# A change to a kernel

A Trainium2 kernel in raw Bass. Each change is traced through the code before it is run; then its result is given, and at the end why.

## The inputs

From the reference program:

~~~python
kernel_name = 'mk_macaron_d1_jaxref_r4_4d23a0'
_drawn_inputs = setup_inputs
def setup_inputs(seed: int=0):
    np.random.seed(seed)
    _w = jnp.asarray
    def _L0_attn_setup():
        import jax, jax.numpy as jnp
        import numpy as np
        EPS = 1e-08
        key = jax.random.key(seed)
        k0, k1, k2, k3 = jax.random.split(key, 4)
        B, S, D = (8, 512, 256)
        scale = 1.0 / np.sqrt(D)
        x = jax.random.normal(k0, (B, S, D), dtype=jnp.float32)
        Wq = jax.random.normal(k1, (D, D), dtype=jnp.float32) * scale
        Wk = jax.random.normal(k2, (D, D), dtype=jnp.float32) * scale
        Wv = jax.random.normal(k3, (D, D), dtype=jnp.float32) * scale
        return {'x': x, 'Wq': Wq, 'Wk': Wk, 'Wv': Wv}
    _L0_attn_in = _L0_attn_setup()
    def _L0_ffn_setup():
        import jax, jax.numpy as jnp
        import numpy as np
        D_MODEL = 256
        H_SHARED = 512
        H_ROUTED = 256
        N_EXPERTS = 8
        TOP_K = 2
        key = jax.random.key(seed)
        ks = jax.random.split(key, 8)
        B, T = (2, 512)
        sc_d = 1.0 / np.sqrt(D_MODEL)
        sc_hs = 1.0 / np.sqrt(H_SHARED)
        sc_hr = 1.0 / np.sqrt(H_ROUTED)
        return {'x': jax.random.normal(ks[0], (B, T, D_MODEL), dtype=jnp.float32), 'router_w': jax.random.normal(ks[1], (N_EXPERTS, D_MODEL), dtype=jnp.float32) * sc_d, 'router_bias': jnp.zeros((N_EXPERTS,), dtype=jnp.float32), 'sw1': jax.random.normal(ks[2], (D_MODEL, H_SHARED), dtype=jnp.float32) * sc_d, 'sw3': jax.random.normal(ks[3], (D_MODEL, H_SHARED), dtype=jnp.float32) * sc_d, 'sw2': jax.random.normal(ks[4], (H_SHARED, D_MODEL), dtype=jnp.float32) * sc_hs, 'ew1': jax.random.normal(ks[5], (N_EXPERTS, D_MODEL, H_ROUTED), dtype=jnp.float32) * sc_d, 'ew2': jax.random.normal(ks[6], (N_EXPERTS, H_ROUTED, D_MODEL), dtype=jnp.float32) * sc_hr}
    _L0_ffn_in = _L0_ffn_setup()
    _d = {'L0_attn_x': _L0_attn_in['x'], 'L0_attn_Wq': _L0_attn_in['Wq'], 'L0_attn_Wk': _L0_attn_in['Wk'], 'L0_attn_Wv': _L0_attn_in['Wv'], 'L0_ffn_router_w': _L0_ffn_in['router_w'], 'L0_ffn_router_bias': _L0_ffn_in['router_bias'], 'L0_ffn_sw1': _L0_ffn_in['sw1'], 'L0_ffn_sw3': _L0_ffn_in['sw3'], 'L0_ffn_sw2': _L0_ffn_in['sw2'], 'L0_ffn_ew1': _L0_ffn_in['ew1'], 'L0_ffn_ew2': _L0_ffn_in['ew2']}
    _x0 = _d['L0_attn_x']
    _d['L0_attn_x'] = jax.random.normal(jax.random.fold_in(jax.random.key(seed), 1), (8, 1024, 256), dtype=_x0.dtype)
    del _x0
    return _d
def setup_inputs(seed=0):
    import zlib
    import numpy as np
    out = dict(_drawn_inputs(seed))
    spreads = {'L0_ffn_router_bias': (0.0, 0.1)}
    factors = {}
    for name, (base, spread) in spreads.items():
        noise = np.random.default_rng([zlib.crc32(name.encode()), seed]).standard_normal(out[name].shape)
        drawn = base * np.exp(spread * noise) if base else spread * noise
        out[name] = jnp.asarray(drawn.astype(out[name].dtype))
    for name, factor in factors.items():
        out[name] = (out[name] * factor).astype(out[name].dtype)
    return out
~~~

## The kernel

This version passes the check below. Parts that the changes do not touch are left out, as marked.

~~~python
from contextlib import ExitStack
import numpy as np
import concourse.bass as bass
from concourse import mybir
F32 = mybir.dt.float32
F32R = mybir.dt.float32r
BF16 = mybir.dt.bfloat16
I32 = mybir.dt.int32
ALU = mybir.AluOpType
ACT = mybir.ActivationFunctionType
AX = mybir.AxisListType
P = 128
B, S, D = 8, 1024, 256
TOKENS = B * S
TILES = TOKENS // P
J = 4
CH = TILES // J
N = J * P
KD = D // P
FS = 512
M = FS // P
E, TOPK = 8, 2
HR = 256
BR = 2 * P
CAP = TOKENS + BR
ROW = D + 8
PAIRS = (TOPK * TOKENS + E * (BR - 1)) // BR
SPARE = E * BR
WAY, LOAD, ADD, SHIFT = 10, 20, 19, 8
EARLY = 12
WEIGHT_BANK = [2, 4, 6]
TURNS = [(PAIRS - i + 3) // 4 for i in range(4)]
LN_EPS, FFT_EPS, GATE_EPS = 1e-5, 1e-8, 1e-9
# ... lines 34 to 40 stand in the diff
    c = np.zeros((P, C_END), np.float32)
    p = np.arange(P)
    c[:, C_ID:C_ID + P] = np.eye(P)
# ... lines 44 to 52 left out
    f = np.arange(NF)[None, :].astype(np.float64)
    ang = 2.0 * np.pi * n * f / D
    fwd = np.zeros((D, D), np.float32)
    fwd[:, :NF] = np.cos(ang)
    fwd[:, NF:] = -np.sin(ang)
    fwd[:, NF] = 1.0 - 2.0 * (np.arange(D) % 2)
# ... lines 59 to 62 left out
    tok = (TOPK * (p[:, None] + P * np.arange(TILES)[None, :])).astype(np.float32)
# ... lines 64 to 67 left out
class Tally:
    def __init__(self, eng, sem):
        self.eng, self.sem, self.n, self.reg = eng, sem, 0, 0
    def link(self, ins):
        self.n += 1
        ins.then_inc(self.sem, 1)
    def settle(self):
        self.eng.wait_ge(self.sem, self.reg + self.n)
def run_steps(eng, step, lo, a, b, hi, unroll, tally=None, per_turn=0):
    for s in range(lo, a):
        step(s, s % unroll, s // unroll)
    n0 = tally.n if tally else 0
    with eng.Fori(0, (b - a) // unroll) as i:
        if tally:
            tally.reg = i * per_turn
        for u in range(unroll):
            step(i * unroll + (a + u), (a + u) % unroll, i + a // unroll)
    if tally:
        assert tally.n - n0 == per_turn, (tally.n - n0, per_turn)
        tally.reg = 0
        tally.n = n0 + per_turn * ((b - a) // unroll)
    for s in range(b, hi):
        step(s, s % unroll, s // unroll)
def inside(c, n):
    return not isinstance(c, int) or 0 <= c < n
def atleast(eng, sem, value):
    if not isinstance(value, int) or value > 0:
        eng.wait_ge(sem, value)
def build(nc, x, wq, wk, wv, rw, rb, sw1, sw3, sw2, ew1, ew2, c_main, c_fwd, c_inv, c_tok, c_fill, c_sign, out):
    ctx = ExitStack()
    with ctx:
        def sb(name, shape, dt):
            return ctx.enter_context(nc.sbuf_tensor(name, shape, dt))
        def sem(name):
            return ctx.enter_context(nc.semaphore(name))
        lists = nc.dram_tensor("lists", (E * CAP + SPARE, ROW), F32, kind="Internal").ap()
        results = nc.dram_tensor("results", (2 * TOKENS + 2 * SPARE, D), F32, kind="Internal").ap()
        X = sb("X", [P, TILES, D], F32)
# ... lines 106 to 108 left out
        tok = sb("tok", [P, TILES], F32)
# ... lines 110 to 134 left out
        def place(phase, name, shape, dt, at=None):
            size = int(np.prod(shape[1:])) * (2 if dt == BF16 else 4)
            if at is None:
                at = cursor.get(phase, 0)
# ... lines 139 to 144 left out
        rows = place("a", "rows", [P, 2, J, ROW], F32)
# ... lines 146 to 153 left out
        slots = place("a", "slots", [P, 2, 2, J], I32, where["inc_b"] + 4 * J * E)
# ... lines 155 to 172 left out
        at = [where["xth"] + (6 + i) * 4 * KD * HR for i in range(2)] + [where["sig_t"], where["ul"] + 4 * M * N]
# ... lines 174 to 179 left out
        XN = place("t", "xn", [P, J, D], F32)
# ... lines 181 to 183 left out
        FQ = place("t", "fq", [P, 2, J, D], F32)
        TA = place("t", "ta", [P, J, HM], F32)
        TB = place("t", "tb", [P, J, HM], F32)
        XN_FIRST = [place("t", f"xn{i}", [P, J, D], F32, where["yg"] + 4 * i * J * D) for i in range(2)]
        XAL_FIRST = place("t", "xal_first", [P, KD, N], F32R, where["fq"] + 4 * J * D)
        VT = place("t", "vt", [P, 2, N], F32)
        WI = place("t", "wi", [P, 2, D], F32)
        RB = place("t", "rb", [P, 2 * J, NF + 1], F32)
        YT = [place("b", f"yt{i}", [P, TOPK * D], F32, at[i]) for i in range(4)]
        bank = ctx.enter_context(nc.psum_tensor("bank", [P, 8, 512], F32))
        def apart(eng):
            eng.sem_inc(s_passed, 1)
        s_passed = sem("passed")
        s_const, s_small, s_raw, s_raw_e = sem("const_in"), sem("small_ok"), sem("raw_in"), [sem("raw_e1"), sem("raw_e2")]
        s_whi, s_wlo, s_ehi, s_elo, s_rps = sem("w_hi"), sem("w_lo"), sem("e_hi"), sem("e_lo"), sem("router_w_ps")
        s_spare, s_mat, s_inv, s_mps, s_mhi, s_mlo = sem("spare_rows"), sem("mat_in"), sem("inv_in"), sem("mat_ps"), sem("mat_hi"), sem("mat_lo")
        s_x = [sem("x_in0"), sem("x_in1")]
        s_var, s_rstd = sem("var_ok"), sem("rstd_ok")
        s_xn, s_tps, s_xh, s_xl = sem("xn_ok"), sem("xt_ps"), sem("xt_h"), sem("xt_l")
        s_rt, s_rsig = sem("router_ps"), sem("router_sig")
        s_logit, s_prob, s_mask, s_rank, s_slot = (sem("logits"), sem("prob_ok"), sem("mask_ok"), sem("rank_ps"),
                                                   sem("slots_ok"))
        s_hps, s_sig, s_u, s_uh, s_ul = sem("h_ps"), sem("sig_ok"), sem("u_ok"), sem("u_hi"), sem("u_lo")
        s_ops, s_xout, s_gated = sem("o_ps"), sem("x_out"), sem("gates_ok")
        s_scat = [sem("scattered0"), sem("scattered1")]
        s_ends, s_tcol, s_trow, s_table, s_tail = (sem("ends_ok"), sem("table_col"), sem("table_ps"), sem("table_ok"),
                                                   sem("tail_rows"))
        s_xb = [sem(f"xb_in{i}") for i in range(4)]
        s_bps, s_bh, s_bl, s_mm1, s_gelu = sem("xb_ps"), sem("xb_h"), sem("xb_l"), sem("h1_ps"), sem("gelu_ok")
        s_goal, s_w1h, s_w1l, s_hh, s_hl, s_yps, s_yok = sem("goal_ok"), sem("w1_h"), sem("w1_l"), sem("ht_h"), sem("ht_l"), sem("y_ps"), sem("y_ok")
        s_ysc = [sem(f"y_out{i}") for i in range(4)]
        s_yg, s_comb, s_txn, s_full, s_atp, s_ah, s_al = (sem("yg_in"), sem("combined"), sem("a_xn"), sem("shift_added"),
                                                         sem("a_xt_ps"), sem("a_xt_h"), sem("a_xt_l"))
        s_kps, s_vps, s_qps, s_cps, s_ptp = sem("k_ps"), sem("v_ps"), sem("q_ps"), sem("c_ps"), sem("p_t_ps")
# ... lines 218 to 224 stand in the diff
        s_dve, s_pool = sem("dve_chain"), sem("pool_chain")
        x_d = x.rearrange("b s d -> (b s) d").rearrange("(t p) d -> p t d", p=P)
# ... lines 227 to 231 left out
        def _(sp):
            sp.dma_start(cst[:], c_main).then_inc(s_const, 16)
            sp.dma_start(tok[:], c_tok).then_inc(s_const, 16)
# ... lines 235 to 247 left out
            sp.dma_start(lists[E * CAP:E * CAP + SPARE, :], fill[SPARE:2 * SPARE, :]).then_inc(s_spare, 16)
            def load_x(c, par, half):
                atleast(sp, s_x[par], half * 16)
                sp.dma_start(X[:, bass.ds(c * J, J), :], x_d[:, bass.ds(c * J, J), :]).then_inc(s_x[par], 16)
            run_steps(sp, load_x, 0, 2, CH, CH, 2)
            def phase_b(layer):
                sp.wait_ge(s_ends, layer + 1)
                for e in range(E):
                    end = sp.value_load(table[0:1, 2 * PAIRS + e:2 * PAIRS + e + 1], min_val=e * CAP,
                                        max_val=e * CAP + TOKENS)
                    sp.dma_start(lists[bass.ds(end, BR), :], fill[e * BR:(e + 1) * BR, :]).then_inc(s_tail, 16)
# ... lines 259 to 261 left out
                for h in range(2):
                    sp.wait_ge(s_scat[h], J * 16 * CH * (layer + 1))
# ... lines 264 to 271 left out
                def last_part(n, slot, q):
# ... lines 273 to 278 left out
                    if inside(n - LOAD - 4, tiles):
                        sp.wait_ge(s_fc, n - (LOAD + 3) + EARLY * J * layer)
                        apart(sp)
                        if layer and slot == 3:
                            c = q - (LOAD // 4 + 1)
                            sp.dma_start(out_d[:, bass.ds(c * J, J), :], X[:, bass.ds(c * J, J), :]).then_inc(s_store, 16)
# ... lines 285 to 307 left out
        def _(pool):
            ch = Tally(pool, s_pool)
            def rstd_of(q, count, chunk=None):
# ... lines 311 to 313 left out
                ch.link(pool.tensor_tensor(shift[:, q, :], mv[:, q, :, 0], neg_one[:], ALU.mult))
# ... lines 315 to 317 left out
                if chunk is None:
                    pool.tensor_tensor(shift[:, q, :], shift[:, q, :], rstd[:, q, :], ALU.mult).then_inc(s_rstd, 1)
                else:
                    ch.link(pool.tensor_tensor(shift[:, q, :], shift[:, q, :], rstd[:, q, :], ALU.mult))
                    apart(pool)
                    ch.link(pool.tensor_scalar(plus_1[:, q, :], rstd[:, q, :], 1.0, 1.0, ALU.add, ALU.mult))
                    ch.settle()
                    apart(pool)
                    ch.link(pool.tensor_copy(rstd_1[:, bass.ds(chunk * J, J)], plus_1[:, q, :]))
                    pool.tensor_copy(shift_a[:, bass.ds(chunk * J, J)], shift[:, q, :]).then_inc(s_rstd, 1)
            def steps_a(layer):
                g0, v0 = CH * layer, 2 * CH * layer
                def step(s, par, half):
                    if inside(s + 3, CH):
# ... lines 332 to 354 stand in the diff
                    pool.wait_ge(s_yok, n + (PAIRS * layer + 1))
                    apart(pool)
                    for blk in range(2):
                        pool.indirect_dma_start(
                            out=results,
                            out_offset=bass.IndirectOffsetOnAxis(ap=goal[:, u, blk:blk + 1], axis=0),
                            in_=YB[:, u % 4, blk, :], in_offset=None).then_inc(s_ysc[u % 4], 16)
                    if layer == 0 and isinstance(n, int) and n in (PAIRS - 5, PAIRS - 3):
                        c = (n - (PAIRS - 5)) // 2
# ... lines 364 to 370 stand in the diff
                def power_sum(lo):
                    part = SQ[:, lo:lo + J]
                    return pool.tensor_tensor(part[:, :, 1:NF], part[:, :, 1:NF], part[:, :, NF + 1:], ALU.add)
                if now:
                    pool.wait_ge(s_ksq, s + 1)
                    power_sum(0).then_inc(s_ksum, 1)
                if prev:
                    pool.wait_ge(s_kvd, s)
                    atleast(pool, s_cps, s - 1)
                    if par == 1:
                        ch.link(pool.tensor_tensor(PX[:, 1, :], KV[:, 0, :], KV[:, 1, :], ALU.add))
                        ch.settle()
                        ch.link(pool.tensor_tensor(PX[:, 2, :], PX[:, 1, :], KV[:, 2, :], ALU.add))
                        ch.settle()
                        pool.tensor_tensor(PX[:, 3, :], PX[:, 2, :], KV[:, 3, :], ALU.add).then_inc(s_px, 1)
                    else:
                        ch.link(pool.tensor_tensor(PX[:, 0, :], PX[:, 3, :], KV[:, 0, :], ALU.add))
                        ch.settle()
                        ch.link(pool.tensor_tensor(PX[:, 1, :], PX[:, 0, :], KV[:, 1, :], ALU.add))
                        ch.settle()
                        pool.tensor_tensor(PX[:, 2, :], PX[:, 1, :], KV[:, 2, :], ALU.add).then_inc(s_px, 1)
                if meanwhile:
                    meanwhile()
                if far and not (isinstance(s, int) and s < 0):
                    rstd_of(par, s + (CH + 3), s + 2)
# ... lines 396 to 415 stand in the diff
            def copy(o, i):
                return act.activation(o, i, ACT.Copy)
# ... lines 418 to 424 left out
            def steps_a(layer):
                g0, v0 = CH * layer, 2 * CH * layer
                def sigmoid_gate(s, m):
                    n = s * M + (g0 * M + m)
                    act.wait_ge(s_hps, n + 1)
                    atleast(act, s_ul, n - 1)
                    act.activation(gate_u[:, m % 2, :], bank[:, 2 + 2 * (m % 2), :], ACT.Sigmoid).then_inc(s_sig, 1)
                def high_u(s, m):
                    n = s * M + (g0 * M + m)
                    act.wait_ge(s_u, n + 1)
                    if m == 0:
                        atleast(act, s_ops, s * 2 + 2 * g0)
                    copy(U["h"][:, m, :], gate_u[:, m % 2, :]).then_inc(s_uh, 1)
                def step(s, par, half):
                    now, nxt, far = inside(s, CH), inside(s + 1, CH), inside(s + 2, CH)
                    if now:
                        high_u(s, 0)
                        high_u(s, 1)
                        sigmoid_gate(s, 2)
                    if nxt:
                        act.wait_ge(s_rt, s + (g0 + 2))
                        atleast(act, s_logit, s + (g0 + 1))
                        act.activation(sig_t[:], bank[0:E, 6, :], ACT.Sigmoid).then_inc(s_rsig, 1)
                    if now:
                        high_u(s, 2)
                        sigmoid_gate(s, 3)
                    if nxt:
# ... lines 452 to 457 stand in the diff
                            atleast(act, s_scat[h], s * 64 + 64 * (g0 + 1) if now else 64 * g0)
                        for j in range(J):
                            ins = act.activation(rows[:, par, j, 0:D],
# ... lines 461 to 470 stand in the diff
                        copy(XT["h"][:, par, :, :], bank[:, 0:2, :]).then_inc(s_xh, 1)
                act.wait_ge(s_wlo, 4 + 3 * layer)
# ... lines 473 to 480 left out
            def phase_b(layer):
                p0 = PAIRS * layer
                def rows_high(s, u):
                    act.wait_ge(s_bps, s + (p0 + 3))
                    atleast(act, s_mm1, s + (p0 - 1))
# ... lines 486 to 492 left out
                def step(s, u, q):
# ... lines 494 to 512 left out
                    if layer and inside(s - SHIFT, TILES):
                        if isinstance(s, int) and s == SHIFT:
                            act.wait_ge(s_xout, 4 * CH)
                        xt = X[:, bass.ds(s - SHIFT, 1), :].rearrange("p a d -> p (a d)")
                        act.activation(xt, xt, ACT.Identity,
                                       bias=shift_a[:, bass.ds(s - SHIFT, 1)]).then_inc(s_full, 1)
                act.wait_ge(s_table, layer + 1)
                act.wait_ge(s_hps, M * CH * (layer + 1))
                run_steps(act, step, -2, 12, PAIRS - 11, TILES + SHIFT if layer else PAIRS, 12)
            def normalised(c, par, to):
                for j in range(J):
                    ins = act.activation(to[:, j, :],
                                         X[:, bass.ds(c * J + j, 1), :].rearrange("p a d -> p (a d)"),
                                         ACT.Identity, bias=shift[:, par, j:j + 1],
                                         scale=rstd[:, par, j:j + 1])
                ins.then_inc(s_txn, 1)
            def attention(s, par, half):
                prev, now, nxt, far = inside(s - 1, CH), inside(s, CH), inside(s + 1, CH), inside(s + 2, CH)
                part = slice(0 if now else J, 2 * J if prev else J)
                power, inverse = SQ[:, part, 0:NF + 1], RB[:, part]
                kq_ps = bank[:, 2:4, :].rearrange("p b (j d) -> p (b j) d", j=2)
# ... lines 534 to 539 stand in the diff
                    if now:
                        act.wait_ge(s_ksum, s + 1)
                        atleast(act, s_kvd, s)
                    if prev:
                        act.wait_ge(s_qsum, s)
                        atleast(act, s_p, s - 1)
                    ca.link(act.activation(inverse, power, ACT.Ln, bias=tiny[:, 0:1]))
                if inside(s - 2, CH):
                    act.wait_ge(s_ptp, s - 1)
                    atleast(act, s_aps, s * 2 - 4)
                    copy(VT[:], bank[:, 0:2, :]).then_inc(s_ph, 1)
                if now or prev:
                    ca.settle()
                    ca.link(act.activation(inverse, inverse, ACT.Exp, scale=0.5))
                if now:
                    act.wait_ge(s_qps, s + 1)
                    atleast(act, s_ptp, s - 1)
                    ca.link(copy(FQ[:, par], kq_ps))
                    ca.settle()
                    act.activation(SQ[:, J:], kq_ps, ACT.Square).then_inc(s_qev, 1)
                if nxt:
                    act.wait_ge(s_atp, s + 2)
                    if now:
                        act.wait_ge(s_qps, s + 1)
                    copy(XA["h"][:], bank[:, 0:2, :]).then_inc(s_ah, 1)
                if now or prev:
                    ca.settle()
                    ca.link(act.activation(inverse, inverse, ACT.Ln, bias=fft_eps[:, 0:1]))
                    ca.settle()
                    act.activation(inverse, inverse, ACT.Exp, scale=-1.0).then_inc(s_root, 1)
                if far:
                    act.wait_ge(s_rstd, s + (CH + 3))
                    atleast(act, s_atp, s + 2)
                    normalised(s + 2, par, XN)
# ... lines 574 to 599 left out
            step_a = steps_a(1)
# ... lines 601 to 603 left out
            act.wait_ge(s_aps, 2 * CH)
# ... lines 605 to 607 left out
        def _(pe):
# ... lines 609 to 620 left out
            def steps_a(layer):
                g0 = CH * layer
                def transposes(c, par):
                    g = c + g0
                    if layer and isinstance(c, int) and c == 2:
                        pe.wait_ge(s_aout, 2 * CH)
                    pe.wait_ge(s_xn, g + 1)
# ... lines 628 to 658 left out
                def hidden(c, par, m):
                    n = c * M + (g0 * M + m)
                    atleast(pe, s_u, n - 1)
                    for w, o in ((1, 2 + 2 * (m % 2)), (3, 3 + 2 * (m % 2))):
                        for k in range(KD):
                            ins = three(bank[:, o, :], lambda h: SW[w, h][:, k * FS + m * P:k * FS + (m + 1) * P],
                                        lambda h: XT[h][:, par, k, :], k == 0, k == KD - 1)
                    ins.then_inc(s_hps, 1)
                def down(c, par, half):
                    g = c + g0
                    if half == 0:
                        pe.wait_ge(s_ul, g * M + M)
                        if inside(c + 1, CH):
                            pe.wait_ge(s_rsig, g + 2)
                        atleast(pe, s_xout, g * 2)
                    elif inside(c + 2, CH):
# ... lines 675 to 681 left out
                    ins.then_inc(s_ops, 1)
                def table_rows():
                    pe.wait_ge(s_tcol, layer + 1)
                    for i in range(2):
                        ins = pe.transpose(bank[0:1, 7, 256 + i * PAIRS:256 + (i + 1) * PAIRS], blocks[0:PAIRS, i:i + 1],
                                           ident[0:PAIRS, 0:PAIRS])
# ... lines 688 to 695 stand in the diff
                        hidden(s, par, 3)
                    if isinstance(s, int) and s == CH - 1:
                        table_rows()
                    if nxt:
                        probabilities(s + 1, 1 - par)
                        hidden(s + 1, 1 - par, 0)
                        hidden(s + 1, 1 - par, 1)
                        ranks(s + 1, 1 - par)
                    if far:
# ... lines 705 to 710 stand in the diff
            def attention_weights(i):
                for m in range(KD):
                    for k in range(KD):
# ... lines 714 to 716 left out
            def transposed(xn):
                for k in range(KD):
                    for j in range(J):
                        ins = pe.transpose(bank[:, k, j * P:(j + 1) * P], xn[:, j, k * P:(k + 1) * P], ident)
                ins.then_inc(s_atp, 1)
            def phase_b(layer):
                p0 = PAIRS * layer
                def load_expert(s, par):
                    pe.reg_load(offset[par], table[0:1, bass.ds(s + PAIRS, 1)])
# ... lines 726 to 730 left out
                def step(s, u, q):
                    par = u % 2
                    if inside(s + 2, PAIRS):
# ... lines 734 to 736 left out
                        if isinstance(s, int) and s == -1:
                            pe.wait_ge(s_xout, 2 * CH * (layer + 1))
# ... lines 739 to 773 left out
                    if layer == 0 and isinstance(s, int) and s == PAIRS:
                        pe.wait_ge(s_txn, 1)
# ... lines 776 to 781 left out
                run_steps(pe, step, -2, 12, PAIRS - 11, PAIRS + 2, 12)
            def attention(s, par, half):
                prev, now, nxt, old = inside(s - 1, CH), inside(s, CH), inside(s + 1, CH), inside(s - 2, CH)
                low = XAL_FIRST if isinstance(s, int) and s == 0 else XA["l"]
                def spectrum(i, to):
                    for j in range(J):
                        for k in range(KD):
                            ins = three(bank[:, to + j // 2, (j % 2) * D:(j % 2 + 1) * D],
                                        lambda h: (XA["h"] if h == "h" else low)[:, k, j * P:(j + 1) * P],
                                        lambda h: WF[h][:, k, i, :],
                                        k == 0, k == KD - 1)
                    return ins
                if now:
                    if isinstance(s, int) and s == 0:
                        pe.wait_ge(s_mlo, 4)
# ... lines 797 to 821 stand in the diff
                    atleast(pe, s_cused, s - 1)
                    before = [None, KV[:, 0, :], PX[:, 1, :], PX[:, 2, :]] if par == 1 else [PX[:, (j + 3) % 4, :]
                                                                                            for j in range(J)]
                    for j in range(J):
                        o = bank[:, 6 + j // 2, (j % 2) * D:(j % 2 + 1) * D]
                        ins = pe.matmul(o, tri_f, KV[:, j, :], start=True, stop=before[j] is None)
# ... lines 828 to 844 stand in the diff
            run_steps(pe, steps_a(0), -2, 2, CH - 2, CH, 2)
            pe.wait_ge(s_elo, 8)
            phase_b(0)
            run_steps(pe, attention, 0, 4, CH - 2, CH, 2)
            attention(CH, 0, CH // 2)
            step_a = steps_a(1)
            pe.wait_ge(s_aout, 2 * CH - 2)
            step_a(-2, 0, -1)
            pe.wait_ge(s_cused, CH)
            step_a(-1, 1, -1)
            pe.wait_ge(s_xl, CH + 2)
            attention(CH + 1, 1, CH // 2)
            run_steps(pe, step_a, 0, 2, CH - 2, CH, 2)
            phase_b(1)
        @block.vector
        def _(dve):
# ... lines 861 to 884 left out
            def steps_a(layer):
                g0 = CH * layer
# ... lines 887 to 893 left out
                def route(c):
# ... lines 895 to 920 left out
                    dve.tensor_tensor_scan(inc_b[:, 1].rearrange("p e j -> p (e j)"), res_j,
                                           slotv.rearrange(flat), 0.0, ALU.mult, ALU.add).then_inc(s_mask, 1)
# ... lines 923 to 970 left out
                def hidden(s, m):
                    n = s * M + (g0 * M + m)
                    gu = gate_u[:, m % 2, :]
                    dve.wait_ge(s_sig, n + 1)
                    ch.link(dve.tensor_tensor(gu, gu, bank[:, 2 + 2 * (m % 2), :], ALU.mult))
                    ch.settle()
                    dve.tensor_tensor(gu, gu, bank[:, 3 + 2 * (m % 2), :], ALU.mult).then_inc(s_u, 1)
# ... lines 978 to 984 left out
                def block_table():
                    G = CH * E
                    used, whole = plan[:, 0, 0:G], plan[:, 1, 0:G].bitcast(I32)
                    begun, cum, at, jump, past, prod = (plan[:, i] for i in (2, 3, 4, 5, 6, 0))
# ... lines 989 to 1009 left out
                    ch.link(dve.tensor_scalar(at[:, G:G + 1], cum[:, G:G + 1], -1.0, float(E * CAP), ALU.mult, ALU.add))
                    ch.link(dve.tensor_scalar(past[:, 0:G], cum[:, 1:1 + G], col, None, ALU.is_le))
                    ch.settle()
                    ch.link(dve.tensor_tensor(jump[:, 0:G], at[:, 1:1 + G], at[:, 0:G], ALU.subtract))
                    ch.link(dve.tensor_tensor(prod[:, 0:G].rearrange(groups, e=E), past[:, 0:G].rearrange(groups, e=E),
                                              bc(cst[:, C_STEP:C_STEP + E].unsqueeze(1), [P, CH, E]), ALU.mult))
                    ch.settle()
                    ch.link(dve.tensor_tensor(jump[:, 0:G], jump[:, 0:G], past[:, 0:G], ALU.mult))
                    ch.link(dve.tensor_reduce(blocks[:, 1:2], prod[:, 0:G], AX.X, ALU.add))
                    ch.settle()
                    ch.link(dve.tensor_reduce(blocks[:, 0:1], jump[:, 0:G], AX.X, ALU.add))
                    ch.settle()
                    dve.tensor_tensor(blocks[:, 0:1], blocks[:, 0:1], col, ALU.add).then_inc(s_tcol, 1)
                def table_out():
                    dve.wait_ge(s_trow, layer + 1)
                    dve.tensor_copy(table[:, 0:2 * PAIRS], bank[0:1, 7, 256:256 + 2 * PAIRS]).then_inc(s_table, 1)
                def step(s, par, half):
# ... lines 1027 to 1043 stand in the diff
                        hidden(s, 2)
                        low_u(s, 2)
                        hidden(s, 3)
                        if isinstance(s, int) and s == CH - 1:
                            table_out()
                    if nxt:
                        route(s + 1)
                    if now:
                        low_u(s, 3)
                    if nxt:
                        hidden(s + 1, 0)
                        places(s + 1, 1 - par)
                        if isinstance(s, int) and s + 2 == CH:
                            expert_ends()
                        hidden(s + 1, 1)
                    if far:
                        dve.wait_ge(s_xh, s + (g0 + 3))
# ... lines 1061 to 1070 left out
            def phase_b(layer):
# ... lines 1072 to 1079 left out
                def weight_low(s, u):
                    e = dve.value_load(table[0:1, bass.ds(s + (PAIRS + 2), 1)], min_val=0, max_val=E - 1)
                    atleast(dve, s_mm1, s + p0)
                    dve.tensor_copy(W1["l"][:, (u + 2) % 3], EW[1, "l"][:].rearrange("p (e n) -> p e n", e=E)
                                    [:, bass.ds(e, 1), :].rearrange("p a n -> p (a n)")).then_inc(s_w1l, 1)
# ... lines 1085 to 1116 left out
                def step_and_tile(s, u, q):
# ... lines 1118 to 1120 left out
                    if layer == 0 and isinstance(s, int) and s in (PAIRS - 4, PAIRS - 3):
                        stats(s - (PAIRS - 4), s - (PAIRS - 4))
                    if layer == 0 and isinstance(s, int) and s == PAIRS:
                        weights_low(0, 1)
                        weights_low(1, 0)
                    if layer == 0 and isinstance(s, int) and s == PAIRS + 1:
                        dve.wait_ge(s_ah, 1)
                        dve.wait_ge(s_yps, PAIRS - 1)
                        low(XAL_FIRST[:], bank[:, 0:2, :], XA["h"][:]).then_inc(s_al, 1)
# ... lines 1130 to 1134 left out
                run_steps(dve, step_and_tile, -2, 24, PAIRS - 11, TILES + ADD if layer else PAIRS + 2, 12, ch, 12)
                if layer == 0:
                    weights_low(2, 2)
# ... lines 1138 to 1154 stand in the diff
                    ch.settle()
                    ch.link(dve.tensor_tensor(KV[:, :, 0:NF + 1], FK[:, :, 0:NF + 1], RB[:, 0:J], ALU.mult))
                    dve.tensor_tensor(KV[:, :, hi], FK[:, :, hi], RB[:, 0:J, 1:NF], ALU.mult).then_inc(s_kvd, 1)
                step_next = meanwhile() if meanwhile else None
                if far and isinstance(s, int) and s + 2 >= EARLY:
                    c = s + 2
                    dve.wait_ge(s_yg, (c - EARLY) * 16 + 16)
                    for k in range(TOPK):
                        for j in range(J):
                            t = c * J + j
                            xt = X[:, bass.ds(t, 1), :].rearrange("p a d -> p (a d)")
                            ins = dve.scalar_tensor_tensor(xt, YG[:, j, k, :], gates[:, k, bass.ds(t, 1)], xt,
                                                           ALU.mult, ALU.add)
# ... lines 1168 to 1174 left out
                    apart(dve)
                if far:
                    stats(s + 2, par)
                if now:
# ... lines 1179 to 1185 stand in the diff
                    dve.tensor_tensor(FK[:], FK[:], v_ps, ALU.mult).then_inc(s_vused, 1)
                    dve.wait_ge(s_vused, s + 1)
# ... lines 1188 to 1205 stand in the diff
            ch.link(dve.scalar_tensor_tensor(tri_b[:], tri_f, 1.0, ident, ALU.subtract, ALU.subtract))
            ch.link(dve.memset(neg_one[:], -1.0))
            ch.link(dve.memset(fft_eps[:], FFT_EPS))
# ... lines 1209 to 1218 left out
            run_steps(dve, steps_a(0), -3, 2, CH - 4, CH + 1, 2, ch, DVE_A)
            phase_b(0)
            run_steps(dve, attention, 0, 4, EARLY - 2, CH, 2, ch, DVE_T)
            def next_layer():
                shared_weights(1)
                step = steps_a(1)
# ... lines 1225 to 1231 stand in the diff
            run_steps(dve, step_a, 0, 2, CH - 4, CH + 1, 2, ch, DVE_A)
            phase_b(1)
_INS = ["L0_attn_x", "L0_attn_Wq", "L0_attn_Wk", "L0_attn_Wv", "L0_ffn_router_w", "L0_ffn_router_bias", "L0_ffn_sw1",
# ... lines 1235 to 1246 left out
~~~

## The check

Each version is built for the chip and then run in the instruction-level simulator with its race detector on. The run must end, and the outputs must be finite and agree with the reference within bounds. A version can fail by a data race, a semaphore race, a deadlock, NaN or inf, wrong values, a read of memory that it has not written, or a refusal by the build. The simulator fills memory that was never written with NaN and refuses most reads of bytes that still belong to an earlier tile.

## Change 1, to the kernel above

~~~diff
--- before.py
+++ after.py
@@ -34,7 +34,7 @@
 NF = D // 2
 HM = NF - 1
 TINY = 1e-30
-DVE_A, DVE_T, POOL_T, ACT_T = 86, 22, 20, 8
+DVE_A, DVE_T, POOL_T, ACT_T = 86, 28, 16, 8
 C_ID, C_TRI, C_ONE, C_RESE, C_RESJ = 0, 128, 256, 384, 416
 C_BASE, C_STEP, C_COL, C_END = 448, 456, 464, 465
 def constants():
@@ -218,7 +218,7 @@
         s_ksq, s_kev, s_ksum, s_root = sem("k_squares"), sem("k_out"), sem("k_sum"), sem("inverse")
         s_vused, s_kvd, s_px, s_cused = sem("v_used"), sem("kv_done"), sem("prefix_ok"), sem("c_used")
         s_qev, s_qsum = sem("q_out"), sem("q_sum")
-        s_pc, s_p, s_ph, s_aps, s_aout = sem("p_sums"), sem("p_ok"), sem("p_h"), sem("a_ps"), sem("a_out")
+        s_p, s_ph, s_aps, s_aout = sem("p_ok"), sem("p_h"), sem("a_ps"), sem("a_out")
         s_act = sem("act_chain")
         s_f = [sem(f"f_in{i}") for i in range(4)]
         s_fc, s_store = sem("f_combined"), sem("stored")
@@ -332,23 +332,24 @@
                         rstd_of(1 - par, s + (v0 + 4))
                     if inside(s + 1, CH):
                         c, g, q = s + 1, s + (g0 + 1), 1 - par
+                        number = rows[:, q, :, D:D + 1]
+                        pool.wait_ge(s_xn, g + 1)
+                        apart(pool)
+                        ch.link(pool.tensor_copy(number, tok[:, bass.ds(c * J, J)].unsqueeze(2)))
                         pool.wait_ge(s_slot, g + 1)
                         for k in range(TOPK):
                             for h in range(2):
                                 atleast(pool, s_scat[h], g * 64 + 32 * k)
-                                number = rows[:, q, 2 * h:2 * h + 2, D:D + 1]
-                                if k == 0:
-                                    ch.link(pool.tensor_copy(number, tok[:, bass.ds(c * J + 2 * h, 2)].unsqueeze(2)))
-                                else:
-                                    apart(pool)
-                                    ch.link(pool.tensor_scalar(number, number, 1.0, 1.0, ALU.add, ALU.mult))
-                                ch.settle()
+                            if k:
                                 apart(pool)
-                                for j in (2 * h, 2 * h + 1):
-                                    pool.indirect_dma_start(
-                                        out=lists,
-                                        out_offset=bass.IndirectOffsetOnAxis(ap=slots[:, q, k, j:j + 1], axis=0),
-                                        in_=rows[:, q, j, :], in_offset=None).then_inc(s_scat[h], 16)
+                                ch.link(pool.tensor_scalar(number, number, 1.0, 1.0, ALU.add, ALU.mult))
+                            ch.settle()
+                            apart(pool)
+                            for j in range(J):
+                                pool.indirect_dma_start(
+                                    out=lists,
+                                    out_offset=bass.IndirectOffsetOnAxis(ap=slots[:, q, k, j:j + 1], axis=0),
+                                    in_=rows[:, q, j, :], in_offset=None).then_inc(s_scat[j // 2], 16)
                 return step
             def phase_b(layer):
                 def step(n, u, q):
@@ -364,7 +365,7 @@
                         rstd_of(c, CH + c + 1, c)
                 run_steps(pool, step, 0, 12, PAIRS - 11, PAIRS, 12)
             pool.wait_ge(s_small, 1)
-            run_steps(pool, steps_a(0), -3, 2, CH - 4, CH, 2, ch, 14)
+            run_steps(pool, steps_a(0), -3, 2, CH - 4, CH, 2, ch, 10)
             phase_b(0)
             def attention(s, par, half, meanwhile=None):
                 prev, now, far = inside(s - 1, CH), inside(s, CH), inside(s + 2, CH)
@@ -396,20 +397,10 @@
                 if now:
                     pool.wait_ge(s_qev, s + 1)
                     power_sum(J).then_inc(s_qsum, 1)
-                if prev:
-                    fq, lo, hi = FQ[:, 1 - par], slice(1, NF), slice(NF + 1, D)
-                    pool.wait_ge(s_cused, s)
-                    ch.link(pool.tensor_tensor(fq[:, :, lo], fq[:, :, lo], fq[:, :, hi], ALU.add))
-                    ch.settle()
-                    pool.tensor_tensor(fq[:, :, hi], TB[:], TA[:], ALU.subtract).then_inc(s_pc, 1)
-                    pool.wait_ge(s_root, s + 1)
-                    pool.wait_ge(s_pc, s)
-                    ch.link(pool.tensor_tensor(fq[:, :, 0:NF + 1], fq[:, :, 0:NF + 1], RB[:, J:], ALU.mult))
-                    pool.tensor_tensor(fq[:, :, hi], fq[:, :, hi], RB[:, J:, 1:NF], ALU.mult).then_inc(s_p, 1)
             run_steps(pool, attention, -2, 4, CH - 2, CH, 2, ch, POOL_T)
             step_a = steps_a(1)
             attention(CH, 0, CH // 2, lambda: step_a(-3, 1, -2))
-            run_steps(pool, step_a, -2, 2, CH - 4, CH, 2, ch, 14)
+            run_steps(pool, step_a, -2, 2, CH - 4, CH, 2, ch, 10)
             phase_b(1)
         @block.scalar
         def _(act):
@@ -452,6 +443,10 @@
                         act.wait_ge(s_logit, s + (g0 + 2))
                         atleast(act, s_gated, s + (g0 + 1))
                         copy(prob[:].rearrange("p j e -> p (j e)"), bank[:, 7, 0:J * E]).then_inc(s_prob, 1)
+                    if now:
+                        high_u(s, 3)
+                    if nxt:
+                        sigmoid_gate(s + 1, 0)
                     if far:
                         act.wait_ge(s_rstd, s + (v0 + 3))
                         for h in range(2):
@@ -461,10 +456,7 @@
                                                  X[:, bass.ds((s + 2) * J + j, 1), :].rearrange("p a d -> p (a d)"),
                                                  ACT.Identity, bias=shift[:, par, j:j + 1], scale=rstd[:, par, j:j + 1])
                         ins.then_inc(s_xn, 1)
-                    if now:
-                        high_u(s, 3)
                     if nxt:
-                        sigmoid_gate(s + 1, 0)
                         sigmoid_gate(s + 1, 1)
                     if far:
                         act.wait_ge(s_tps, s + (g0 + 3))
@@ -534,6 +526,7 @@
                 if now:
                     act.wait_ge(s_kps, s + 1)
                     act.activation(SQ[:, 0:J], kq_ps, ACT.Square).then_inc(s_ksq, 1)
+                if now:
                     atleast(act, s_kvd, s)
                     copy(FK[:], kq_ps).then_inc(s_kev, 1)
                 if now or prev:
@@ -688,8 +681,6 @@
                     ins.then_inc(s_trow, 1)
                 def step(s, par, half):
                     now, nxt, far = inside(s, CH), inside(s + 1, CH), inside(s + 2, CH)
-                    if now:
-                        hidden(s, par, 2)
                     if nxt:
                         router(s + 1, 1 - par)
                     if now:
@@ -705,6 +696,9 @@
                         transposes(s + 2, par)
                     if now:
                         down(s, par, 0)
+                    if nxt:
+                        hidden(s + 1, 1 - par, 2)
+                    if now:
                         down(s, par, 1)
                 pe.wait_ge(s_wlo, 4 + 3 * layer)
                 return step
@@ -797,25 +791,22 @@
                     pe.wait_ge(s_al, s + 1)
                     atleast(pe, s_qev, s)
                     spectrum(0, 2).then_inc(s_kps, 1)
+                if now:
+                    atleast(pe, s_vused, s)
+                    atleast(pe, s_aout, s * 2 - 4)
+                    spectrum(1, 4).then_inc(s_vps, 1)
                 if old:
                     pe.wait_ge(s_p, s - 1)
-                    atleast(pe, s_aout, s * 2 - 4)
+                    atleast(pe, s_ph, s - 2)
                     for r in range(2):
                         for j in range(J):
                             ins = pe.transpose(bank[:, r, j * P:(j + 1) * P], FQ[:, par, j, r * NF:(r + 1) * NF], ident)
                     ins.then_inc(s_ptp, 1)
                 if now:
-                    atleast(pe, s_vused, s)
-                    spectrum(1, 4).then_inc(s_vps, 1)
-                if now:
                     pe.wait_ge(s_kev, s + 1)
                     if isinstance(s, int) and s == 0:
                         pe.wait_ge(s_mlo, 6)
                     spectrum(2, 2).then_inc(s_qps, 1)
-                if nxt:
-                    pe.wait_ge(s_txn, s + 2)
-                    atleast(pe, s_ph, s - 1)
-                    transposed(XN_FIRST[1] if isinstance(s, int) and s == 0 else XN)
                 if prev:
                     pe.wait_ge(s_kvd, s)
                     pe.wait_ge(s_px, s)
@@ -828,17 +819,22 @@
                         if before[j] is not None:
                             ins = pe.matmul(o, ones_f, before[j], start=False, stop=True)
                     ins.then_inc(s_cps, 1)
+                if nxt:
+                    pe.wait_ge(s_txn, s + 2)
+                    atleast(pe, s_ph, s - 1)
+                    transposed(XN_FIRST[1] if isinstance(s, int) and s == 0 else XN)
                 if old:
                     if isinstance(s, int) and s == 2:
                         pe.wait_ge(s_inv, 16)
                     pe.wait_ge(s_ph, s - 1)
-                    if nxt:
-                        pe.wait_ge(s_al, s + 2)
+                    if now:
+                        pe.wait_ge(s_vused, s + 1)
+                    to = 0 if isinstance(s, int) and s == CH + 1 else 4
                     for half_ in range(2):
                         for i in range(2):
                             j = 2 * half_ + i
                             for r in range(2):
-                                ins = pe.matmul(bank[:, half_, i * D:(i + 1) * D], VT[:, r, j * P:(j + 1) * P],
+                                ins = pe.matmul(bank[:, to + half_, i * D:(i + 1) * D], VT[:, r, j * P:(j + 1) * P],
                                                 WI[:, r, :], start=(r == 0), stop=(r == 1))
                         ins.then_inc(s_aps, 1)
             router_weights()
@@ -1027,17 +1023,20 @@
                     now, nxt, far = inside(s, CH), inside(s + 1, CH), inside(s + 2, CH)
                     if isinstance(s, int) and s == CH - 1:
                         block_table()
+                    def shared_out(h):
+                        dve.wait_ge(s_ops, s * 2 + (2 * g0 + h - 1))
+                        xc = X[:, bass.ds(s * J + (2 * h - J), 2), :]
+                        dve.scalar_tensor_tensor(xc, bank[:, 6 if h == 0 else 0, :].rearrange("p (j d) -> p j d", j=2),
+                                                 0.5, xc, ALU.mult, ALU.add).then_inc(s_xout, 1)
                     if inside(s - 1, CH):
-                        for h in range(2):
-                            dve.wait_ge(s_ops, s * 2 + (2 * g0 + h - 1))
-                            xc = X[:, bass.ds(s * J + (2 * h - J), 2), :]
-                            dve.scalar_tensor_tensor(xc, bank[:, 6 if h == 0 else 0, :].rearrange("p (j d) -> p j d", j=2),
-                                                     0.5, xc, ALU.mult, ALU.add).then_inc(s_xout, 1)
+                        shared_out(0)
                     if inside(s + 3, CH):
                         if layer == 0:
                             dve.wait_ge(s_x[1 - par], half * 16 + 32 + 16 * par)
                             apart(dve)
                         stats(s + 3, 1 - par)
+                    if inside(s - 1, CH):
+                        shared_out(1)
                     if now:
                         low_u(s, 0)
                         low_u(s, 1)
@@ -1138,17 +1137,19 @@
             def attention(s, par, half, meanwhile=None):
                 prev, now, nxt, far = inside(s - 1, CH), inside(s, CH), inside(s + 1, CH), inside(s + 2, CH)
                 lo, hi = slice(1, NF), slice(NF + 1, D)
-                if inside(s - 3, CH):
-                    dve.wait_ge(s_txn, s - 2)
+                def attended(c, at):
+                    dve.wait_ge(s_txn, c + 1)
                     for h in range(2):
-                        dve.wait_ge(s_aps, s * 2 + (h - 5))
+                        dve.wait_ge(s_aps, c * 2 + (h + 1))
                         apart(dve)
                         for i in range(2):
-                            t = s * J + (2 * h + i - 3 * J)
+                            t = c * J + (2 * h + i)
                             xt = X[:, bass.ds(t, 1), :].rearrange("p a d -> p (a d)")
                             ins = dve.scalar_tensor_tensor(xt, xt, rstd_1[:, bass.ds(t, 1)],
-                                                           bank[:, h, i * D:(i + 1) * D], ALU.mult, ALU.add)
+                                                           bank[:, at + h, i * D:(i + 1) * D], ALU.mult, ALU.add)
                         ins.then_inc(s_aout, 1)
+                if isinstance(s, int) and s == CH + 2:
+                    attended(CH - 1, 0)
                 if prev:
                     dve.wait_ge(s_root, s)
                     atleast(dve, s_cps, s - 1)
@@ -1179,7 +1180,6 @@
                     v_ps = bank[:, 4:6, :].rearrange("p b (j d) -> p (b j) d", j=2)
                     dve.wait_ge(s_kev, s + 1)
                     dve.wait_ge(s_vps, s + 1)
-                    atleast(dve, s_pc, s - 1)
                     ch.link(dve.tensor_tensor(TA[:], FK[:, :, lo], v_ps[:, :, hi], ALU.mult))
                     ch.link(dve.tensor_tensor(TB[:], FK[:, :, hi], v_ps[:, :, lo], ALU.mult))
                     ch.settle()
@@ -1188,18 +1188,30 @@
                     ch.link(dve.tensor_tensor(FK[:, :, lo], FK[:, :, lo], FK[:, :, hi], ALU.subtract))
                     ch.settle()
                     ch.link(dve.tensor_tensor(FK[:, :, hi], TA[:], TB[:], ALU.add))
+                if prev:
+                    c_ps, fq = bank[:, 6:8, :].rearrange("p b (j d) -> p (b j) d", j=2), FQ[:, 1 - par]
+                    ch.settle()
+                    dve.wait_ge(s_cps, s)
+                    dve.wait_ge(s_qev, s)
+                    ch.link(dve.tensor_tensor(TA[:], c_ps[:, :, lo], fq[:, :, hi], ALU.mult))
+                    ch.link(dve.tensor_tensor(TB[:], c_ps[:, :, hi], fq[:, :, lo], ALU.mult))
+                    ch.settle()
+                    dve.tensor_tensor(fq, c_ps, fq, ALU.mult).then_inc(s_cused, 1)
                 if nxt:
                     dve.wait_ge(s_ah, s + 2)
                     low(XA["l"][:], bank[:, 0:2, :], XA["h"][:]).then_inc(s_al, 1)
                 if prev:
-                    c_ps, fq = bank[:, 6:8, :].rearrange("p b (j d) -> p (b j) d", j=2), FQ[:, 1 - par]
-                    ch.settle()
-                    dve.wait_ge(s_cps, s)
-                    dve.wait_ge(s_qev, s)
-                    ch.link(dve.tensor_tensor(TA[:], c_ps[:, :, lo], fq[:, :, hi], ALU.mult))
-                    ch.link(dve.tensor_tensor(TB[:], c_ps[:, :, hi], fq[:, :, lo], ALU.mult))
-                    ch.settle()
-                    dve.tensor_tensor(fq, c_ps, fq, ALU.mult).then_inc(s_cused, 1)
+                    dve.wait_ge(s_cused, s)
+                    ch.link(dve.tensor_tensor(fq[:, :, lo], fq[:, :, lo], fq[:, :, hi], ALU.add))
+                    ch.settle()
+                    ch.link(dve.tensor_tensor(fq[:, :, hi], TB[:], TA[:], ALU.subtract))
+                if inside(s - 2, CH) and (prev or not isinstance(s, int)):
+                    attended(s - 2, 4)
+                if prev:
+                    ch.settle()
+                    dve.wait_ge(s_root, s + 1)
+                    ch.link(dve.tensor_tensor(fq[:, :, 0:NF + 1], fq[:, :, 0:NF + 1], RB[:, J:], ALU.mult))
+                    dve.tensor_tensor(fq[:, :, hi], fq[:, :, hi], RB[:, J:, 1:NF], ALU.mult).then_inc(s_p, 1)
                 return step_next
             dve.wait_ge(s_const, 32)
             ch.link(dve.tensor_copy(ones_b[:], ones_f))
@@ -1225,7 +1237,6 @@
                 step(-3, 1, -2)
                 return step
             step_a = attention(CH, 0, CH // 2, next_layer)
-            attention(CH + 1, 1, CH // 2)
             step_a(-2, 0, -1)
             step_a(-1, 1, -1)
             attention(CH + 2, 0, CH // 2 + 1)
~~~

### Trace

**1. The hunks in order.**
- Constants: DVE_T 22→28, POOL_T 20→16. `s_pc` is removed.
- Pool `steps_a`: `number` is written once per chunk for all four j after `s_xn`. The scatters are regrouped, and the tally goes 14→10.
- Pool attention: the four q operations on FQ and the `s_p` increment leave.
- Act `steps_a`: `high_u(s,3)` and `sigmoid_gate(s+1,0)` move ahead of the rows write. In act attention, an `if now` is split.
- PE `steps_a`: `hidden(·,2)` moves into the previous step, between the two `down` halves.
- PE attention: v spectrum moves ahead of the FQ transpose, `transposed` moves after c_ps, and the attention product goes to banks 4,5 (0,1 at s=CH+1).
- DVE `steps_a`: `shared_out(1)` follows `stats`.
- DVE attention: `attended(s-2,4)` replaces the s-3 form, the q work arrives, and `attention(CH+1)` is dropped.

**2. Tallies.** DVE attention gains three links per step: the fq lo add, the fq hi subtract and the first RB multiply. Over two steps, 22+6=28. Pool attention loses two links per step, so 20-4=16. Pool `steps_a` had four number links and now has two, so 14-4=10. All three agree with the assert. DVE_A stays at 86, because `shared_out` links nothing.

**3. Does the early `number` write hit rows that a scatter still reads?** For chunk c, Pool waits `s_xn, g+1`. Act incremented it in step c-2, after `s_scat[h]` reached `s*64 + 64*(g0+1)`. For c=2, layer 0, that is s=0 and 64: two ways × two j × 16, all of chunk 0 in each half. For c=0 of layer 1 the wait is 64*16, the whole first layer. The other slot's DMAs touch `rows[:,1-q]`. For k=1 both halves are waited to g*64+32 before `number` is incremented, and `settle` precedes the DMAs. The final 64*CH matches SP's wait. For layer 1 the write follows Act's rows writes in the same overlaid region. Covered.

**4. Moving the sigmoid breaks an implied order.** Previously `s_slot` for chunk s followed `sigmoid_gate(s,0)`, which followed Act's rows write for s+1. That write reads `shift`/`rstd`. Pool's `rstd_of(1-par, …)` in step s overwrites that slot. Is it still ordered? It consumes the statistics of DVE step s, and DVE ended step s-1 with `dve.wait_ge(s_xh, s + (g0 + 3))`. At s=0 that means chunk 1's XT, which needs its transpose and therefore its `s_xn`. The reader is finished. The opening lines of `rstd_of`, where the statistics wait sits, are left out; its count argument is printed.

**5. `hidden(s+1,2)` on PE.** It writes banks 2,3 after `s_u >= n-1`. For chunk 1, n=6 and the wait is 5, so DVE's `hidden(1,0)` has consumed those banks. XT slot 1-par is correct, and Act refills slot par only. Chunk 0's m=2 runs in step -1, chunk 15's in step 14, and step 15 issues none: every m once, in order 0,1,2,3. Could it deadlock before `down(s,1)`? DVE `hidden(s+1,0)` needs `sigmoid_gate(s+1,0)`, which needs PE's earlier `hidden(s+1,0)` and `s_ul >= (s+1)*4-1`, from `low_u(s,2)`. Nothing there needs `down(s,1)`. `down(s,0)` needs `low_u(s,3)`, served by the moved `high_u(s,3)`, whose `s_u` arrives before DVE's route. The chain advances.

**6. `shared_out(1)` later, reading bank 0.** PE next writes bank 0 in `transposes(s+2)`, after `hidden(s+1,0)`, which waits `s_u` for (s,2). DVE issues that after `shared_out(1)`, and DVE is a strict FIFO. `shared_out(0)` keeps its relation to bank 6. The router's own guard lines are left out, but the moved `hidden(s,2)` still precedes it on PE.

**7. Banks 4,5 in attention.**
- Step s: v writes after `s_vused >= s` and `s_aout >= 2s-4`. At s=3 that is 2, meaning `attended(0,4)` from DVE step 2. At s=8 it is 12, chunks 0..5.
- The product writes after `s_vused >= s+1`, so v of this step has been read.
- At s=CH=16 there is no v and no direct `s_aout` wait, while banks 4,5 hold chunk 13. PE has passed `s_p >= 15`, whose increment in DVE step 15 is issued after `attended(13,4)` on the FIFO. That orders it.
- At s=17 the product goes to banks 0,1, and DVE reads `attended(15, 0)`. The destinations agree.

**8. Banks 0,1.** The FQ transpose follows `s_al >= s+1` and `s_ph >= s-2`. `transposed` follows `s_ph >= s-1`, Act's VT copy of this step. At s=CH+1, `s_xl >= CH+2` clears the next layer's transposes. The product then waits for `s_ph >= CH`. `transposes(2)` of layer 1 waits `s_aout >= 2*CH`. No overlap remains.

**9. q work on DVE.** TA and TB are settled before `s_cused`. DVE waits on `s_cused` before reading fq, settles between the lo add and the hi subtract, and settles before the RB multiplies. `s_root >= s+1` covers RB[J:]. Act overwrites RB only after `s_p >= s-1` and `s_kvd >= s`. Act rewrites FQ[par] after `s_ptp >= s-1`. The next TA write comes after a settle, so removing `s_pc` leaves no gap. All operands are SBUF with the former shapes; c_ps is the only PSUM input of its instructions.

**10. Is there a cycle in attention?** DVE step s waits `s_aps` up to 2s-2. PE reaches that after `s_kev`, `s_px`, `s_txn >= s+2` (Act step s-1), `s_ph >= s-1` and `s_vused >= s+1`. DVE has already issued `s_kvd` and `s_vused`. Act needs `s_p >= s-1` from the previous DVE step and `s_qsum >= s` from the previous Pool step. `s_root` needs `s_atp`, which PE issues before the product. No wait points forward.

**11. Layer change.** `attended(14,4)` now runs in `attention(CH)`, and the dropped `attention(CH+1)` contained only that work. PE's `s_aout >= 30` precedes layer 1's `hidden(0,1)` in banks 4,5. Could Pool's step -2 overwrite phase-t bytes while DVE still does q work? Its `rstd_of` needs stats that DVE issues after the q work. Step -3 preceded the q work before too. PE's extra `hidden(0,2)` before `attention(CH+1)` needs Act's and DVE's step -1; PE's ranks there already depend on DVE's route and Act's probabilities. The Act ordering lines are left out.

**12. Weighing.** No fault was found. The riskiest new access is the product written into v's banks 4,5, closed by `s_vused >= s+1`, `s_aout >= 2s-4` and, at s=CH, the in-order `s_p`. The remaining doubt is unseen Act lines and overlays at the layer change. The forecast is a pass.

Verdict before the run: it passes the check (chance of passing: 86 in 100).

### Result

The version passed the check. It also gave the right result on a Trainium2 chip.

## Why change 1 passed

A near version failed with a semaphore race:

~~~text
SemaphoreRace: Pool (I-1901) increments semaphore 140:scattered0 from 64 to 80 and is not ordered after Activation (I-3600)'s wait for it >= 64, which can be met by Pool (I-1875) (incremented it to 48), Pool (I-1878) (incremented it to 64) and also by Pool (I-1878) (incremented it to 64) and this update: on hardware the wait may pass after either.
~~~

From that version to this one:

~~~diff
--- before.py
+++ after.py
@@ -339,7 +339,7 @@
                         pool.wait_ge(s_slot, g + 1)
                         for k in range(TOPK):
+                            for h in range(2):
+                                atleast(pool, s_scat[h], g * 64 + 32 * k)
                             if k:
-                                for h in range(2):
-                                    pool.wait_ge(s_scat[h], g * 64 + 32)
                                 apart(pool)
                                 ch.link(pool.tensor_scalar(number, number, 1.0, 1.0, ALU.add, ALU.mult))
~~~

The riskiest place is the regrouped Pool scatters. All of them increment `s_scat[j // 2]`, the same two semaphores that Act waits on with `atleast(act, s_scat[h], s * 64 + 64 * (g0 + 1) if now else 64 * g0)`. At s=0 in layer 0 that wait is 64: chunk 0's two ways, two j per half, 16 each.

The near version waited only under `if k:`, to g*64+32. Chunk 1's first k=0 scatter could therefore start while chunk 0's last ones were in flight. Its message shows this: an increment of `scattered0` from 64 to 80 is not ordered after Act's wait for 64.

Here `atleast(pool, s_scat[h], g * 64 + 32 * k)` stands outside the `if`. Before chunk 1's k=0 scatters Pool waits for 64, and before k=1 for 96, so at most one group of two DMAs per half is in flight. Act's value can then be met only by the increments it means.

The deciding rule is the message's. The Trainium skill's DMA page gives the hardware reason: with two DMAs in flight on one semaphore, the later one's early engine completions can fill the count before the earlier has landed. The version also gave the right result on a chip; the near version on a chip is not run.

The trace in hindsight. The forecast was right. Step 3 came nearest. It counted 64 per half correctly and showed that the early `number` write is safe. Of Pool's own scatter waits it cited only the k=1 one, g*64+32. It never asked whether chunk g's k=0 increments could meet Act's wait, the near version's fault, so the g*64 wait went unnamed. Steps 4, 6 and 11 leaned on left-out lines: the opening of `rstd_of`, the router's guard, and Act's ordering at the layer change. The result agrees with their conclusions without showing those lines.

To carry over. When DMAs that share a completion semaphore are regrouped, check that every group, the first of each chunk included, waits for the full earlier count, or is ordered after the other engine's wait, before it adds to a semaphore that engine waits on. Protecting the source buffer alone does not show this.
